# Pacing of the indirect row transfers that the Pool queue issues in dispatch and send-back

A Trainium2 kernel in raw Bass, reviewed for correctness before it was run.

## The reference

~~~python
import numpy as np
import jax
import jax.numpy as jnp
def _softmax(x, axis=-1):
    return jax.nn.softmax(x, axis=axis)
def _gelu(x):
    return jax.nn.gelu(x, approximate=True)
def _silu(x):
    return jax.nn.silu(x)
def _sigmoid(x):
    return jax.nn.sigmoid(x)
def _layernorm(x, axis=-1, eps=1e-05):
    m = jnp.mean(x, axis=axis, keepdims=True)
    v = jnp.var(x, axis=axis, keepdims=True)
    return (x - m) / jnp.sqrt(v + eps)
def _scatter_add(tgt, idx, src, axis=0):
    return tgt.at[idx].add(src)
def _segment_sum(src, seg, n):
    return jax.ops.segment_sum(src, seg, n)
kernel_name = 'mk_seq_postln_d1_jaxref_r8_c46488'
def setup_inputs(seed: int=0):
    np.random.seed(seed)
    _w = jnp.asarray
    def _L0_attn_setup():
        import jax, jax.numpy as jnp
        import numpy as np
        B, L, D_MODEL, D_STATE, D_HIDDEN = (4, 512, 128, 32, 512)
        RMIN, RMAX, MAX_PHASE = (0.8, 0.95, 2.0 * np.pi)
        def _lru_scan(lam, Bu):
            lam_b = jnp.broadcast_to(lam, Bu.shape)
            def comb(a, b):
                return (a[0] * b[0], b[0] * a[1] + b[1])
            _, states = jax.lax.associative_scan(comb, (lam_b, Bu), axis=1)
            return states
        def _reference_tuple_inner(x3d, nu_log, theta_log, B_re, B_im, C_re, C_im, D_mat, W1, W2, res_logit):
            lam = jnp.exp(-jnp.exp(nu_log) + 1j * jnp.exp(theta_log))
            gamma = jnp.sqrt(1.0 - jnp.abs(lam) ** 2)
            Bn = gamma[:, None] * (B_re + 1j * B_im)
            Bu = jnp.einsum('bld,nd->bln', x3d.astype(jnp.complex64), Bn)
            states = _lru_scan(lam.astype(jnp.complex64), Bu)
            y = jnp.einsum('bln,mn->blm', states, C_re + 1j * C_im).real + jnp.einsum('bld,md->blm', x3d, D_mat)
            z = jax.nn.gelu(y @ W1) @ W2
            out = x3d + jax.nn.sigmoid(res_logit) * z
            st = states[:, -1]
            return (out, st)
        key = jax.random.key(seed)
        ks = jax.random.split(key, 10)
        u1 = jax.random.uniform(ks[0], (D_STATE,))
        u2 = jax.random.uniform(ks[1], (D_STATE,))
        nu_log = jnp.log(-0.5 * jnp.log(u1 * (RMAX ** 2 - RMIN ** 2) + RMIN ** 2))
        theta_log = jnp.log(MAX_PHASE * u2)
        B_re = jax.random.normal(ks[2], (D_STATE, D_MODEL)) / np.sqrt(2.0 * D_MODEL)
        B_im = jax.random.normal(ks[3], (D_STATE, D_MODEL)) / np.sqrt(2.0 * D_MODEL)
        C_re = jax.random.normal(ks[4], (D_MODEL, D_STATE)) / np.sqrt(D_STATE)
        C_im = jax.random.normal(ks[5], (D_MODEL, D_STATE)) / np.sqrt(D_STATE)
        D_mat = jax.random.normal(ks[6], (D_MODEL, D_MODEL)) / np.sqrt(D_MODEL)
        W1 = jax.random.normal(ks[7], (D_MODEL, D_HIDDEN)) * np.sqrt(2.0 / D_MODEL)
        W2 = jax.random.normal(ks[8], (D_HIDDEN, D_MODEL)) * np.sqrt(2.0 / D_HIDDEN)
        res_logit = jnp.asarray(-1.0, dtype=jnp.float32)
        x3d = jax.random.normal(ks[9], (B, L, D_MODEL), dtype=jnp.float32)
        return {'x3d': x3d, 'nu_log': nu_log, 'theta_log': theta_log, 'B_re': B_re, 'B_im': B_im, 'C_re': C_re, 'C_im': C_im, 'D_mat': D_mat, 'W1': W1, 'W2': W2, 'res_logit': res_logit}
    _L0_attn_in = _L0_attn_setup()
    def _L0_ffn_setup():
        import jax, jax.numpy as jnp
        import numpy as np
        TOP_K = 2
        key = jax.random.key(seed)
        ks = jax.random.split(key, 6)
        B, S, D, E, H = (4, 256, 128, 8, 512)
        x = jax.random.normal(ks[0], (B, S, D), dtype=jnp.float32)
        Wg = jax.random.normal(ks[1], (D, E), dtype=jnp.float32) * 0.02
        W1 = jax.random.normal(ks[2], (E, D, H), dtype=jnp.float32) * 0.02
        b1 = jnp.zeros((E, H), dtype=jnp.float32)
        W2 = jax.random.normal(ks[3], (E, H, D), dtype=jnp.float32) * 0.02
        b2 = jnp.zeros((E, D), dtype=jnp.float32)
        return {'x': x, 'Wg': Wg, 'W1': W1, 'b1': b1, 'W2': W2, 'b2': b2}
    _L0_ffn_in = _L0_ffn_setup()
    _d = {'L0_attn_x3d': _L0_attn_in['x3d'], 'L0_attn_nu_log': _L0_attn_in['nu_log'], 'L0_attn_theta_log': _L0_attn_in['theta_log'], 'L0_attn_B_re': _L0_attn_in['B_re'], 'L0_attn_B_im': _L0_attn_in['B_im'], 'L0_attn_C_re': _L0_attn_in['C_re'], 'L0_attn_C_im': _L0_attn_in['C_im'], 'L0_attn_D_mat': _L0_attn_in['D_mat'], 'L0_attn_W1': _L0_attn_in['W1'], 'L0_attn_W2': _L0_attn_in['W2'], 'L0_attn_res_logit': _L0_attn_in['res_logit'], 'L0_ffn_Wg': _L0_ffn_in['Wg'], 'L0_ffn_W1': _L0_ffn_in['W1'], 'L0_ffn_b1': _L0_ffn_in['b1'], 'L0_ffn_W2': _L0_ffn_in['W2'], 'L0_ffn_b2': _L0_ffn_in['b2']}
    _x0 = _d['L0_attn_x3d']
    _d['L0_attn_x3d'] = jax.random.normal(jax.random.fold_in(jax.random.key(seed), 1), (16, 256, 128), dtype=_x0.dtype)
    del _x0
    return _d
def reference(L0_attn_x3d, L0_attn_nu_log, L0_attn_theta_log, L0_attn_B_re, L0_attn_B_im, L0_attn_C_re, L0_attn_C_im, L0_attn_D_mat, L0_attn_W1, L0_attn_W2, L0_attn_res_logit, L0_ffn_Wg, L0_ffn_W1, L0_ffn_b1, L0_ffn_W2, L0_ffn_b2):
    def _L0_attn_ref(x3d, nu_log, theta_log, B_re, B_im, C_re, C_im, D_mat, W1, W2, res_logit):
        import jax, jax.numpy as jnp
        import numpy as np
        B, L, D_MODEL, D_STATE, D_HIDDEN = (4, 512, 128, 32, 512)
        RMIN, RMAX, MAX_PHASE = (0.8, 0.95, 2.0 * np.pi)
        def _lru_scan(lam, Bu):
            lam_b = jnp.broadcast_to(lam, Bu.shape)
            def comb(a, b):
                return (a[0] * b[0], b[0] * a[1] + b[1])
            _, states = jax.lax.associative_scan(comb, (lam_b, Bu), axis=1)
            return states
        def _reference_tuple_inner(x3d, nu_log, theta_log, B_re, B_im, C_re, C_im, D_mat, W1, W2, res_logit):
            lam = jnp.exp(-jnp.exp(nu_log) + 1j * jnp.exp(theta_log))
            gamma = jnp.sqrt(1.0 - jnp.abs(lam) ** 2)
            Bn = gamma[:, None] * (B_re + 1j * B_im)
            Bu = jnp.einsum('bld,nd->bln', x3d.astype(jnp.complex64), Bn)
            states = _lru_scan(lam.astype(jnp.complex64), Bu)
            y = jnp.einsum('bln,mn->blm', states, C_re + 1j * C_im).real + jnp.einsum('bld,md->blm', x3d, D_mat)
            z = jax.nn.gelu(y @ W1) @ W2
            out = x3d + jax.nn.sigmoid(res_logit) * z
            st = states[:, -1]
            return (out, st)
        return _reference_tuple_inner(x3d, nu_log, theta_log, B_re, B_im, C_re, C_im, D_mat, W1, W2, res_logit)[0]
    def _L0_ffn_ref(x, Wg, W1, b1, W2, b2):
        import jax, jax.numpy as jnp
        import numpy as np
        TOP_K = 2
        B, S, D = x.shape
        E = Wg.shape[1]
        xf = x.reshape(-1, D)
        T = xf.shape[0]
        logits = xf @ Wg
        probs = jax.nn.softmax(logits, axis=-1)
        weights, indices = jax.lax.top_k(probs, TOP_K)
        cw = jnp.zeros((T, E), dtype=x.dtype).at[jnp.arange(T)[:, None], indices].set(weights)
        out = jnp.zeros_like(xf)
        for e in range(E):
            h = jax.nn.gelu(xf @ W1[e] + b1[e], approximate=False)
            y = h @ W2[e] + b2[e]
            out = out + y * cw[:, e:e + 1]
        return out.reshape(B, S, D)
    x = L0_attn_x3d
    x = _layernorm(x + _L0_attn_ref(x, L0_attn_nu_log, L0_attn_theta_log, L0_attn_B_re, L0_attn_B_im, L0_attn_C_re, L0_attn_C_im, L0_attn_D_mat, L0_attn_W1, L0_attn_W2, L0_attn_res_logit), axis=-1)
    x = _layernorm(x + _L0_ffn_ref(x, L0_ffn_Wg, L0_ffn_W1, L0_ffn_b1, L0_ffn_W2, L0_ffn_b2), axis=-1)
    return x
_drawn_inputs = setup_inputs
def setup_inputs(seed=0):
    import zlib
    import numpy as np
    out = dict(_drawn_inputs(seed))
    spreads = {'L0_ffn_b1': (0.0, 0.8), 'L0_ffn_b2': (0.0, 0.36)}
    factors = {'L0_ffn_W1': 4.673, 'L0_ffn_W2': 4.239}
    for name, (base, spread) in spreads.items():
        noise = np.random.default_rng([zlib.crc32(name.encode()), seed]).standard_normal(out[name].shape)
        drawn = base * np.exp(spread * noise) if base else spread * noise
        out[name] = jnp.asarray(drawn.astype(out[name].dtype))
    for name, factor in factors.items():
        out[name] = (out[name] * factor).astype(out[name].dtype)
    return out
~~~

## The kernel before

This version passed the check below.

Parts that the change does not touch are left out, as marked.

~~~python
from contextlib import ExitStack
import concourse.bass as bass
from concourse import mybir
P = 128
F32 = mybir.dt.float32
F32R = mybir.dt.float32r
U32 = mybir.dt.uint32
I32 = mybir.dt.int32
ALU = mybir.AluOpType
ACT = mybir.ActivationFunctionType
AX_X = mybir.AxisListType.X
D = 128
NS = 32
H = 512
HB = H // P
E = 8
CHUNK = 512
QT = CHUNK // P
ROW = D + 2
EPS = 1e-5
ROUND = 1.5 * 2.0**23
ROUND15 = 1.5 * 2.0**8
TWO_PI = 6.283185
BIG = 3.0e38
SQ = 3
SLOTS = SQ * P
GC = 2
ROUTE3 = 1
PIECES = (0, 6, 10, 13, 16)
FB = 4
YO = 20
def wait(eng, sem, value):
    if isinstance(value, int) and value <= 0:
        return
    eng.wait_ge(sem, value)
def build(nc, x, nu_log, theta_log, B_re, B_im, C_re, C_im, D_mat, W1, W2, res_logit,
          Wg, FW1, fb1, FW2, fb2, out):
    NSEQ, S, _ = x.shape
    T = NSEQ * S
    NCH = T // CHUNK
    NT = T // P
    NG = NCH // GC
    GT = GC * QT
    pairs = [2 * GT * P * (g + 1) for g in range(NG)]
    MT = (pairs[-1] + E * (SLOTS - 1)) // SLOTS
    sure = [-(-(n - E * (SLOTS - 1)) // SLOTS) for n in pairs]
    assert sure[0] <= 0 < sure[1]
    ends = sure[1:-1] + [MT]
    PHASES = len(ends)
    begins = [0] + ends[:-1]
    MMAX = max(b - a for a, b in zip(begins, ends))
    NSL = MT * SLOTS
    CAP = T + SLOTS
    ZROW = E * CAP
    x_t = x.rearrange("b s d -> (b s) d").rearrange("(c q p) d -> c p q d", q=QT, p=P)
    out_t = out.rearrange("b s d -> (b s) d").rearrange("(c q p) d -> c p q d", q=QT, p=P)
    ctx = ExitStack()
    with ctx:
        def sb(name, shape, dt=F32):
            return ctx.enter_context(nc.sbuf_tensor(name, shape, dt))
        def sem(name):
            return ctx.enter_context(nc.semaphore(name))
        slots_d = nc.dram_tensor("slots_d", [ZROW + SLOTS, ROW], F32, kind="Internal").ap()
        results_d = nc.dram_tensor("results_d", [NSL + 2 * T, D], F32, kind="Internal").ap()
        bank = [ctx.enter_context(nc.psum_tensor(f"bank{i}", [P, 512], F32)) for i in range(8)]
        XT_PS, BU_PS, Y_PS, Z_PS, R_PS, LG_PS = bank[0], bank[1], bank[2], bank[5], bank[6], bank[7]
        H_PS = [bank[3], bank[4]]
        XTB_PS, ZB_PS, YB_PS = bank[0], [bank[1], bank[2]], [bank[5], bank[6]]
        ident = sb("ident", [P, P])
        ones = sb("ones", [P, P])
        before = sb("before", [P, P])
        rev = sb("rev", [P, E])
        place = sb("place", [P, 2, NT])
        dump = sb("dump", [P, MT * SQ])
        jio = sb("jio", [P, 2, MMAX])
        restart = sb("restart", [P, E * GT])
        zeros = sb("zeros", [P, SQ * ROW])
        base_e = sb("base_e", [P, 4])
        halves = sb("halves", [P, 4])
        minus = sb("minus", [P, 4])
        epss = sb("epss", [P, 8])
        mhalves = sb("mhalves", [P, 4])
        logs = sb("logs", [P, 4])
        exps = sb("exps", [P, 4])
        negnu = sb("negnu", [P, 1])
        decay = sb("decay", [P, 1])
        om = sb("om", [P, 1])
        gam = sb("gam", [P, 1])
        turn = sb("turn", [P, 4])
        late = sb("late", [P, 4 * CHUNK])
        early = sb("early", [P, max(4 * P + 2 * NS + S, 2 * GT * (2 * E + 1) + 2 * MMAX * E)])
        steps = early[:, 4 * P + 2 * NS:4 * P + 2 * NS + S]
        ph, ph2 = (late[:, n * CHUNK:(n + 1) * CHUNK].rearrange("p (a s) -> p a s", a=2) for n in range(2))
        cs = sb("cs", [P, 2, S])
        tin = sb("tin", [P, S])
        rdec = sb("rdec", [P, 2, S])
        sgl = sb("sgl", [P, 4])
        ball, dm = early[:, 0:P], early[:, P:2 * P]
        cc = early[:, 2 * P:4 * P].rearrange("p (a n) -> p a n", a=2)
        cre, cim = early[:, 4 * P:4 * P + NS], early[:, 4 * P + NS:4 * P + 2 * NS]
        bt_h, bt_l = sb("bt_h", [P, P], F32R), sb("bt_l", [P, P], F32R)
        dt_h, dt_l = sb("dt_h", [P, P], F32R), sb("dt_l", [P, P], F32R)
        wcs = sb("wcs", [P, 2, P])
        wuse = [sb(f"wuse{i}", [P, 4, H], F32R) for i in range(2)]
        w1_h, w1_l, w2_h, w2_l = (wuse[1][:, n, :] for n in range(4))
        wg = sb("wg", [P, E])
        wgc = sb("wgc", [P, E])
        fst = late[:, 2 * CHUNK:4 * CHUNK].rearrange("p (a h) -> p a h", a=2)
        fw = sb("fw", [P, E, 4 * H], F32R)
        fbias = sb("fbias", [P, E, HB + 1])
        buse = sb("buse", [P, 2, HB + 1])
        work = sb("work", [P, max(YO * SLOTS, 11 * CHUNK)])
        pt, ut, qc, qs = (work[:, n * CHUNK:(n + 1) * CHUNK] for n in range(4))
        xr = work[:, 4 * CHUNK:6 * CHUNK].rearrange("p (k q d) -> p k q d", k=2, q=QT)
        xt32 = work[:, 6 * CHUNK:9 * CHUNK].rearrange("p (k n) -> p k n", k=3)
        aw_st = work[:, 9 * CHUNK:11 * CHUNK].rearrange("p (a h) -> p a h", a=2)
        yo = work[:, 0:YO * SLOTS].rearrange("p (m q d) -> p m q d", m=YO, q=SQ)
        xt_h, xt_l = sb("xt_h", [P, 2, CHUNK], F32R), sb("xt_l", [P, 2, CHUNK], F32R)
        y_h, y_l = sb("y_h", [P, CHUNK], F32R), sb("y_l", [P, CHUNK], F32R)
        h32 = sb("h32", [P, 2, CHUNK])
        h_h, h_l = sb("h_h", [P, HB, CHUNK], F32R), sb("h_l", [P, HB, CHUNK], F32R)
        rt = sb("rt", [P, CHUNK])
        st6 = sb("st6", [P, QT, 6])
        mv = sb("mv", [P, QT, 2])
        var_e = sb("var_e", [P, QT])
        nmean = sb("nmean", [P, QT])
        rstd = sb("rstd", [P, NT])
        nmr = sb("nmr", [P, QT])
        rows = sb("rows", [P, 2, NT, ROW])
        bst = rows[0:E, 0].rearrange("p t r -> p (t r)")[:, 0:H + D]
        lg = sb("lg", [P, NT, E])
        m12 = sb("m12", [P, 2, GT])
        s12 = sb("s12", [P, 2, GT])
        n = GT * E
        oh = late[:, 0:2 * n].rearrange("p (k t e) -> p k t e", k=2, e=E)
        lg2, dst = (late[:, i * n:(i + 1) * n].rearrange("p (t e) -> p t e", e=E) for i in (2, 3))
        hits, incl = (late[:, i * n:(i + 1) * n] for i in (4, 5))
        eq, sc = (early[:, i * n:(i + 1) * n].rearrange("p (t e) -> p t e", e=E) for i in range(2))
        dk = sb("dk", [P, 2, GT])
        slot_i = sb("slot_i", [P, 2, NT], U32)
        xin, xex = (early[:, 2 * n + i * GT * (E + 1):2 * n + (i + 1) * GT * (E + 1)] for i in range(2))
        den = sb("den", [P, GT])
        rden = sb("rden", [P, GT])
        cnt = sb("cnt", [P, 2, E])
        filled = sb("filled", [P, NG + 1, E])
        taken = sb("taken", [P, PHASES, E])
        tl = sb("tl", [P, 8, E])
        origin = sb("origin", [P, 2, E + 1])
        at = 2 * n + 2 * GT * (E + 1)
        cmp, cmpd = (early[:, at + i * MMAX * E:at + (i + 1) * MMAX * E].rearrange("p (m e) -> p m e", e=E) for i in range(2))
        ej, rj = sb("ej", [P, MMAX]), sb("rj", [P, MMAX])
        experts = sb("experts", [P, MT], I32)
        first = sb("first", [P, MT], I32)
        tails = sb("tails", [P, E], I32)
        ht_h = [h_h[:, b, 0:SLOTS] for b in range(HB)]
        ht_l = [h_l[:, b, 0:SLOTS] for b in range(HB)]
        xb = late[:, 4 * CHUNK - 2 * SQ * ROW:].rearrange("p (k q r) -> p k q r", k=2, q=SQ)
        xbt_h = [xt_h[:, k, 0:SLOTS] for k in range(2)]
        xbt_l = [xt_l[:, k, 0:SLOTS] for k in range(2)]
        yt = rt
        wslot = sb("wslot", [P, MT * SQ])
        dest = sb("dest", [P, MT * SQ], U32)
        sent = rows[:, 1].rearrange("p t r -> p (t r)")
        def both_results(c):
            home, at = (sent, c) if c < NCH // 2 else (work, c - NCH // 2)
            return home[:, 2 * at * CHUNK:2 * (at + 1) * CHUNK]
        def y01(c):
            return both_results(c).rearrange("p (q k d) -> p k q d", k=2, d=D)
        r3 = late[:, 0:FB * CHUNK].rearrange("p (k q d) -> p k q d", k=FB, q=QT)
        res = fw[:, :, :].rearrange("p e h -> p (e h)")[:, 0:NCH * CHUNK].bitcast(F32).rearrange("p (c q d) -> p c q d", c=NCH, q=QT)
        FQ = FB * QT
        f_st6 = early[:, 0:6 * FQ].rearrange("p (k q n) -> p k q n", k=FB, q=QT)
        f_mv = early[:, 6 * FQ:8 * FQ].rearrange("p (k q n) -> p k q n", k=FB, q=QT)
        f_var, f_nmean, f_rstd, f_nmr = (early[:, n * FQ:(n + 1) * FQ].rearrange("p (k q) -> p k q", k=FB) for n in range(8, 12))
        SUM_PS = [bank[i] for i in (1, 2, 0, 3, 4, 7)]
        names = """zero_ready const_ready par_loaded b_loaded aw_loaded
            exps_ready negnu_ready decay_ready om_ready gam_ready dve_link pool_link ones_ready sig_exp cs_ready
            tables_ready cc_ready setup_t setup_sb w_ready wgm_ready wgc_ready fw_hi fw_lo
            xT_ready xt_sb x_lo bu_ready p_ready u_ready q_ready y_ready y_hi y_lo
            pre_a h_act hh_ready hl_ready z_ready r_ready st_ready mv_ready ve_ready rstd_ready nmr_ready
            rt_ready row0_ready row1_ready lg_ready lg_sb
# ... lines 182 to 191 left out
        GROUP = kept // 3
        assert kept % 3 == 0 and ends[PHASES - 2] <= kept
        dispatched = [sem(f"dispatched{i}") for i in range(NG)]
        returned = [sem(f"returned{i}") for i in range(4)]
        y_loaded = [sem(f"y_loaded{i}") for i in range(NCH)]
        stored = sem("stored")
        NFW = 2 * E
        ROUTING = {GC * g + GC + 1: g for g in range(NG - 1)}
        def pieces(c):
            return range(*PIECES[c:c + 2]) if c + 1 < len(PIECES) else range(0)
        def fw_src(n):
            return FW1[n] if n < E else FW2[n - E].rearrange("(c p) d -> p c d", p=P)
        def fw_stage(n):
            return fst[:, n % 2, :]
        def fw_stage_in(n):
            return fst[:, n % 2, :] if n < E else fst[:, n % 2, :].rearrange("p (c d) -> p c d", c=HB)
        def fw_dst(n, part):
            place = 2 * (n // E) + part
            return fw[:, n % E, place * H:(place + 1) * H]
        def wait_loaded(eng, g, k):
            eng.wait_ge(xb_loaded[k], 8 * (g - k) + 16)
        block = ctx.enter_context(nc.Block())
        @block.sync
        def _(sp):
            def over_states(src):
                return bass.AP(tensor=src.tensor, offset=0, ap=[[0, 4], [1, NS], [1, 1]])
            sp.dma_start(logs[:, 0:1], over_states(theta_log)).then_inc(sm["par_loaded"], 16)
            sp.dma_start(logs[:, 1:2], over_states(nu_log)).then_inc(sm["par_loaded"], 16)
            sp.dma_start(logs[:, 2:3], bass.AP(tensor=res_logit.tensor, offset=0, ap=[[0, P], [1, 1]])).then_inc(sm["par_loaded"], 16)
            for k in range(4):
                sp.dma_start(ball[k * NS:(k + 1) * NS, :], B_re if k in (0, 3) else B_im).then_inc(sm["b_loaded"], 16)
            sp.dma_start(xr[:, 0], x_t[0]).then_inc(xr_loaded[0], 16)
            sp.dma_start(cre[:], C_re).then_inc(sm["b_loaded"], 16)
            sp.dma_start(cim[:], C_im).then_inc(sm["b_loaded"], 16)
            sp.dma_start(dm[:], D_mat).then_inc(sm["b_loaded"], 16)
            sp.dma_start(xr[:, 1], x_t[1]).then_inc(xr_loaded[1], 16)
            sp.dma_start(aw_st[:, 0, :], W1).then_inc(sm["aw_loaded"], 16)
            sp.dma_start(aw_st[:, 1, :].rearrange("p (c d) -> p c d", c=HB),
                         W2.rearrange("(c p) d -> p c d", p=P)).then_inc(sm["aw_loaded"], 16)
            sp.dma_start(wg[:], Wg).then_inc(sm["bias_loaded"], 16)
            sp.dma_start(bst[:, 0:H], fb1).then_inc(sm["bias_loaded"], 16)
            sp.dma_start(bst[:, H:H + D], fb2).then_inc(sm["bias_loaded"], 16)
            def weights(n):
                wait(sp, sm["fw_lo"], n - 1)
                sp.dma_start(fw_stage_in(n), fw_src(n)).then_inc(fst_loaded[n % 2], 16)
            for n in range(2):
                weights(n)
            def zero_rows(row):
                return slots_d[bass.ds(row, SLOTS), :].rearrange("(p q) r -> p (q r)", q=SQ)
            sp.wait_ge(sm["zero_ready"], 1)
            sp.dma_start(zero_rows(ZROW), zeros[:]).then_inc(sm["prefilled"], 16)
            def x_load(c):
                sp.wait_ge(sm["xT_ready"], c - 1)
                sp.dma_start(xr[:, c % 2], x_t[c]).then_inc(xr_loaded[c % 2], 16)
            x_load(2)
            x_load(3)
            for c in range(NCH):
                for n in pieces(c):
                    if n + 2 < NFW:
                        weights(n + 2)
                if c + 4 < NCH:
                    x_load(c + 4)
            sp.wait_ge(sm["fw_lo"], NFW)
            def load(g, k):
                row = sp.value_load(first[0:1, g:g + 1], min_val=0, max_val=ZROW)
                wait(sp, sm["xTb_ready"], g - 1)
                wait(sp, sm["meta_ready"], g - 1)
                sp.dma_start(xb[:, k], slots_d[bass.ds(row, SLOTS), :].rearrange("(p q) r -> p q r", q=SQ)).then_inc(xb_loaded[k], 16)
            def zero_tails():
                sp.wait_ge(sm["tails_ready"], 1)
                for e in range(E):
                    row = sp.value_load(tails[0:1, e:e + 1], min_val=0, max_val=ZROW)
                    sp.dma_start(zero_rows(row), zeros[:]).then_inc(sm["tails_zero"], 16)
            sp.wait_ge(dispatched[0], 16 * 2 * GT)
            for n in range(PHASES):
                if n == PHASES - 1:
                    zero_tails()
                    sp.wait_ge(sm["prefilled"], 16)
                    sp.wait_ge(sm["tails_zero"], 16 * E)
                sp.wait_ge(sm["route_ready"], n + 1)
                sp.wait_ge(dispatched[n + 1], 16 * 2 * GT)
                for g in range(begins[n], ends[n]):
                    load(g, g % 2)
            def results(c):
                src = results_d[NSL:NSL + 2 * T, :].rearrange("(c p j) d -> c p (j d)", c=NCH, p=P)[c]
                sp.dma_start(both_results(c), src).then_inc(y_loaded[c], 16)
            for i in range(3):
                sp.wait_ge(returned[i], 16 * SQ * GROUP)
            sp.wait_ge(returned[3], 16 * SQ * YO)
            for c in range(NCH):
                results(c)
            for c in range(NCH):
                sp.wait_ge(sm["f_res"], c + 1)
                if c == NCH - 1:
                    sp.wait_ge(sm["f_res_last"], 1)
                sp.dma_start(out_t[c], res[:, c]).then_inc(stored, 16)
            sp.wait_ge(stored, 16 * NCH)
        @block.gpsimd
        def _(pool):
            pool.memset(ident[:], 0.0).then_inc(sm["pool_link"], 1)
            pool.memset(base_e[:], 2.718281828459045)
            pool.memset(minus[:], -1.0)
            pool.memset(halves[:], 0.5)
            pool.memset(mhalves[:], -0.5).then_inc(sm["pool_link"], 1)
            pool.iota(steps[:], [[1, S]], base=0, channel_multiplier=0, allow_small_or_imprecise_dtypes=True).then_inc(sm["const_ready"], 1)
            pool.wait_ge(sm["par_loaded"], 16 * 3)
            pool.wait_ge(sm["pool_link"], 2)
            pool.tensor_tensor(exps[:, 0:2], base_e[:, 0:2], logs[:, 0:2], ALU.pow).then_inc(sm["exps_ready"], 1)
            pool.wait_ge(sm["exps_ready"], 1)
            pool.tensor_tensor(negnu[:], exps[:, 1:2], minus[:, 0:1], ALU.mult).then_inc(sm["negnu_ready"], 1)
            pool.wait_ge(sm["negnu_ready"], 1)
            pool.tensor_tensor(decay[:], base_e[:, 0:1], negnu[:], ALU.pow).then_inc(sm["decay_ready"], 1)
            pool.affine_select(out=ident[:], in_=ident[:], compare_op=ALU.not_equal, fill=1.0, base=0,
                               pattern=[[-1, P]], channel_multiplier=1).then_inc(sm["const_ready"], 1)
            pool.wait_ge(sm["om_ready"], 1)
            pool.tensor_tensor(gam[:], om[:], halves[:, 0:1], ALU.pow).then_inc(sm["gam_ready"], 1)
            pool.tensor_tensor(exps[:, 2:3], logs[:, 2:3], minus[:, 0:1], ALU.mult).then_inc(sm["pool_link"], 1)
            pool.wait_ge(sm["pool_link"], 3)
            pool.tensor_tensor(sgl[:, 1:2], base_e[:, 0:1], exps[:, 2:3], ALU.pow).then_inc(sm["sig_exp"], 1)
            pool.memset(zeros[:], 0.0).then_inc(sm["zero_ready"], 1)
            pool.memset(ones[:], 1.0).then_inc(sm["pool_link"], 1)
            pool.memset(taken[:, 0, :], 0.0)
            pool.memset(restart[:], 1.0).then_inc(sm["pool_link"], 1)
            pool.memset(epss[:, 0:4], EPS / 4)
            pool.memset(epss[:, 4:8], EPS).then_inc(sm["ones_ready"], 1)
            pool.wait_ge(sm["pool_link"], 5)
            pool.affine_select(out=before[:], in_=ones[:], compare_op=ALU.is_gt, fill=0.0, base=0,
                               pattern=[[1, P]], channel_multiplier=-1).then_inc(sm["const_ready"], 1)
            pool.iota(rev[:], [[-1, E]], base=E, channel_multiplier=0, allow_small_or_imprecise_dtypes=True)
            for k in range(2):
                pool.iota(place[:, k, :], [[2 * CHUNK, NCH], [2, QT]], base=NSL + k, channel_multiplier=2 * QT, allow_small_or_imprecise_dtypes=True)
                pool.iota(jio[:, k, :], [[(1, SLOTS)[k], MMAX]], base=0, channel_multiplier=0, allow_small_or_imprecise_dtypes=True)
                pool.iota(origin[:, k, :], [[CAP, E + 1]], base=0, channel_multiplier=0, allow_small_or_imprecise_dtypes=True)
            pool.iota(dump[:], [[P, MT * SQ]], base=0, channel_multiplier=1, allow_small_or_imprecise_dtypes=True)
            pool.iota(filled[:, 0, :], [[CAP, E]], base=-1, channel_multiplier=0, allow_small_or_imprecise_dtypes=True)
            pool.memset(restart[:, :].rearrange("p (e t) -> p e t", e=E)[:, :, 0:1], 0.0).then_inc(sm["const_ready"], 1)
            def weights(n):
                pool.wait_ge(fst_loaded[n % 2], 16 * (n // 2 + 1))
                pool.tensor_copy(fw_dst(n, 0), fw_stage(n)).then_inc(sm["fw_hi"], 1)
                pool.wait_ge(sm["fw_hi"], n + 1)
                pool.tensor_tensor(fw_dst(n, 1), fw_stage(n), fw_dst(n, 0).bitcast(F32), ALU.subtract).then_inc(sm["fw_lo"], 1)
            def norm(c):
                pool.wait_ge(sm["mv_ready"], QT * (c + 1))
                wait(pool, sm["row0_ready"], c)
                pool.tensor_tensor(var_e[:], mv[:, :, 1], epss[:, 0:4], ALU.add).then_inc(sm["ve_ready"], 1)
                pool.tensor_tensor(nmean[:], mv[:, :, 0], minus[:], ALU.mult)
                pool.wait_ge(sm["ve_ready"], c + 1)
                pool.tensor_tensor(rstd[:, QT * c:QT * (c + 1)], var_e[:], mhalves[:], ALU.pow).then_inc(sm["rstd_ready"], 1)
                pool.wait_ge(sm["rstd_ready"], c + 1)
                pool.tensor_tensor(nmr[:], nmean[:], rstd[:, QT * c:QT * (c + 1)], ALU.mult).then_inc(sm["nmr_ready"], 1)
            def dispatch(g, half):
                if half == 0:
                    pool.wait_ge(sm["routed"], g + 1)
                    pool.wait_ge(sm["row1_ready"], GC * (g + 1))
                for i in range(GT * g + QT * half, GT * g + QT * (half + 1)):
                    for k in range(2):
                        pool.indirect_dma_start(out=slots_d, out_offset=bass.IndirectOffsetOnAxis(ap=slot_i[:, k, i:i + 1], axis=0),
                                                in_=rows[:, k, i, :], in_offset=None).then_inc(dispatched[g], 16)
            def send_back(g):
                pool.wait_ge(sm["yo_ready"], g + 1)
                for q in range(SQ):
                    pool.indirect_dma_start(out=results_d, out_offset=bass.IndirectOffsetOnAxis(ap=dest[:, SQ * g + q:SQ * g + q + 1], axis=0),
                                            in_=yo[:, g % YO, q, :], in_offset=None).then_inc(returned[min(g // GROUP, 3)], 16)
            for c in range(NCH + 2):
                if c >= 2:
                    norm(c - 2)
                for n in pieces(c):
                    weights(n)
                if c >= GC + 2:
                    dispatch((c - GC - 2) // GC, (c - GC - 2) % GC)
            for half in range(GC):
                dispatch(NG - 1, half)
            for g in range(MT):
                send_back(g)
            def final_norm(c, k):
                pool.wait_ge(sm["f_mv"], QT * c + QT)
                wait(pool, sm["f_res"], c + 1 - FB)
                pool.tensor_tensor(f_var[:, k], f_mv[:, k, :, 1], epss[:, 4:8], ALU.add).then_inc(sm["f_ve"], 1)
                pool.tensor_tensor(f_nmean[:, k], f_mv[:, k, :, 0], minus[:], ALU.mult)
                pool.wait_ge(sm["f_ve"], c + 1)
                pool.tensor_tensor(f_rstd[:, k], f_var[:, k], mhalves[:], ALU.pow).then_inc(sm["f_rstd"], 1)
                pool.wait_ge(sm["f_rstd"], c + 1)
                pool.tensor_tensor(f_nmr[:, k], f_nmean[:, k], f_rstd[:, k], ALU.mult).then_inc(sm["f_nmr"], 1)
            for c in range(NCH):
                final_norm(c, c % FB)
        @block.scalar
        def _(act):
            def x_copy(c):
                act.wait_ge(sm["xT_ready"], c + 1)
                wait(act, sm["r_ready"], c - 2)
                act.copy(xt32[:, c % 3, :], XT_PS[:])
                wait(act, sm["y_ready"], c - 1)
                act.copy(xt_h[:, c % 2, :], XT_PS[:]).then_inc(sm["xt_sb"], 1)
            def rows_of(c):
                act.wait_ge(sm["nmr_ready"], c + 1)
                for q in range(QT):
                    i = QT * c + q
                    last = act.activation(rows[:, 0, i, 0:D], R_PS[:, q * D:(q + 1) * D], ACT.Identity, bias=nmr[:, q:q + 1], scale=rstd[:, i:i + 1])
                last.then_inc(sm["row0_ready"], 1)
                act.wait_ge(sm["row0_ready"], c + 1)
                act.copy(rows[:, 1, QT * c:QT * (c + 1), 0:D], rows[:, 0, QT * c:QT * (c + 1), 0:D]).then_inc(sm["row1_ready"], 1)
            def y_high(c):
                act.wait_ge(sm["y_ready"], c + 1)
                wait(act, sm["pre_a"], HB * c)
                act.copy(y_h[:], Y_PS[:]).then_inc(sm["y_hi"], 1)
            def x_high(g, k):
                act.wait_ge(sm["xTb_ready"], g + 1)
                wait(act, sm["preb_ready"], HB * (g - 1))
                act.copy(xbt_h[k], XTB_PS[:, 0:SLOTS]).then_inc(sm["xb_hi"], 1)
            def chunk(c):
                for b in range(HB):
                    n = HB * c + b
                    act.wait_ge(sm["pre_a"], n + 1)
                    wait(act, sm["hl_ready"], n - 1)
                    act.activation(h32[:, b % 2, :], H_PS[b % 2][:], ACT.Gelu_apprx_tanh).then_inc(sm["h_act"], 1)
                    act.wait_ge(sm["h_act"], n + 1)
                    wait(act, sm["z_ready"], n + 1 - HB)
                    act.copy(h_h[:, b, :], h32[:, b % 2, :]).then_inc(sm["hh_ready"], 1)
                    if b == 1 and c + 2 < NCH:
                        x_copy(c + 2)
                if c + 1 < NCH:
                    y_high(c + 1)
                if c >= 2:
                    rows_of(c - 2)
                if c in ROUTING:
                    softmax_exp(ROUTING[c])
                    act.preload_act_table_set("gelu_apprx_tanh_and_others")
            def softmax_exp(g):
                act.wait_ge(sm["xin_ready"], g + 1)
                n = GT * (E + 1)
                act.activation(xex[:, 0:n], xin[:, 0:n], ACT.Exp).then_inc(sm["xex_ready"], 1)
            act.wait_ge(sm["b_loaded"], 16 * 7)
            for a, b, src, sign in ((0, 0, cre, 1.0), (0, 1, cim, -1.0), (1, 0, cim, -1.0), (1, 1, cre, -1.0)):
                places = cc[:, a, :].rearrange("p (r b n) -> p r b n", r=2, b=2)[:, :, b, :]
                act.activation(places, src[:, :].rearrange("p (a n) -> p a n", a=1).to_broadcast([P, 2, NS]),
                               ACT.Copy, scale=sign).then_inc(sm["cc_ready"], 1)
            x_copy(0)
            act.wait_ge(sm["tables_ready"], 1)
            act.activation(cs[:, :, :].rearrange("p a s -> p (a s)"), ph[:, :, :].rearrange("p a s -> p (a s)"),
                           ACT.Sin, scale=TWO_PI).then_inc(sm["cs_ready"], 1)
            x_copy(1)
            act.preload_act_table_set("gelu_apprx_tanh_and_others")
            y_high(0)
            for c in range(NCH):
                chunk(c)
            act.preload_act_table_set("gelu_and_others")
            def evacuate(g, k):
                act.wait_ge(sm["zb_ready"], HB * (g + 1))
                wait(act, sm["yT_ready"], g)
                act.activation(yt[:, 0:SLOTS], ZB_PS[k][:, 0:SLOTS], ACT.Identity,
                               bias=buse[:, k, HB:HB + 1]).then_inc(sm["yt_ready"], 1)
            def step(g, k, now, prev, nxt, far, nth):
                if prev and not now:
                    evacuate(g - 1, 1 - k)
                if now:
                    act.wait_ge(sm["w2use_ready"], g + 1)
                    for b in range(HB):
                        act.wait_ge(sm["preb_ready"], HB * g + (b + 1))
                        wait(act, sm["hbl_ready"], HB * g + (b - 1))
                        act.activation(h32[:, b % 2, 0:SLOTS], H_PS[b % 2][:, 0:SLOTS], ACT.Gelu,
                                       bias=buse[:, k, b:b + 1]).then_inc(sm["gelu_b"], 1)
                        if b % 2 == 0:
                            act.wait_ge(sm["gelu_b"], HB * g + (b + 1))
                            wait(act, sm["zb_ready"], HB * g + (b + 1 - HB))
                            act.copy(ht_h[b], h32[:, b % 2, 0:SLOTS]).then_inc(sm["hbh_ready"], 1)
                        if b == 1 and prev:
                            evacuate(g - 1, 1 - k)
                        if b == 1 and nxt:
                            x_high(g + 1, 1 - k)
                if prev:
                    act.wait_ge(sm["yT_ready"], g)
                    act.wait_ge(sm["meta_ready"], g)
                    for q in range(SQ):
                        i = (g - 1) * SQ + q
                        w = wslot[:, i:i + 1] if isinstance(i, int) else wslot[:, bass.ds(i, 1)]
                        last = act.activation(row_of_yo(g - 1, q), YB_PS[1 - k][:, q * D:(q + 1) * D], ACT.Copy, scale=w)
                    last.then_inc(sm["yo_ready"], 1)
            def row_of_yo(g, q):
                if isinstance(g, int):
                    return yo[:, g % YO, q, :]
                return yo[:, bass.ds(g % YO, 1), q, :].rearrange("p a d -> p (a d)")
            def second_exp():
                softmax_exp(NG - 1)
                act.preload_act_table_set("gelu_and_others")
            x_high(0, 0)
            rows_of(NCH - 2)
            def sent_back(i):
                return lambda: act.wait_ge(returned[i], 16 * SQ * GROUP)
            walk(act, MT, step, {ROUTE3: lambda: act.wait_ge(sm["rt_ready"], NCH),
                                 ROUTE3 + 1: lambda: rows_of(NCH - 1), ROUTE3 + 3: second_exp,
                                 **{YO + 1 + GROUP * i: sent_back(i) for i in range(3)}})
            def final_apply(c, k):
                act.wait_ge(sm["f_nmr"], c + 1)
                for q in range(QT if c < NCH - 1 else QT // 2):
                    last = act.activation(res[:, c, q, :], r3[:, k, q, :], ACT.Identity, bias=f_nmr[:, k, q:q + 1], scale=f_rstd[:, k, q:q + 1])
                last.then_inc(sm["f_res"], 1)
            for c in range(NCH):
                final_apply(c, c % FB)
        @block.vector
        def _(dve):
            chain = [0]
            def link(ins):
                chain[0] += 1
                ins.then_inc(sm["dve_link"], 1)
                dve.wait_ge(sm["dve_link"], chain[0])
            dve.wait_ge(sm["exps_ready"], 1)
            link(dve.tensor_scalar(turn[:, 0:1], exps[:, 0:1], 0.15915494309189535, None, ALU.mult))
            link(dve.tensor_scalar(turn[:, 1:2], turn[:, 0:1], ROUND, -ROUND, ALU.add, ALU.add))
            link(dve.tensor_tensor(turn[:, 0:1], turn[:, 0:1], turn[:, 1:2], ALU.subtract))
            link(dve.tensor_scalar(turn[:, 2:3], turn[:, 0:1], ROUND15, -ROUND15, ALU.add, ALU.add))
            link(dve.tensor_tensor(turn[:, 3:4], turn[:, 0:1], turn[:, 2:3], ALU.subtract))
            dve.wait_ge(sm["decay_ready"], 1)
# ... lines 504 to 653 left out
            def route_tiles(n):
# ... lines 655 to 670 left out
                link(dve.tensor_reduce(rj[:, 0:M], cmpd[:, 0:M, :], AX_X, ALU.add))
                dve.tensor_scalar(experts[:, a:b], ej[:, 0:M], float(E - 1), None, ALU.min)
                link(dve.scalar_tensor_tensor(out=rj[:, 0:M], in0=rj[:, 0:M], scalar=origin[:, 1, 0:1], in1=jio[:, 1, 0:M], op0=ALU.add, op1=ALU.add))
                dve.tensor_scalar(first[:, a:b], rj[:, 0:M], float(ZROW), None, ALU.min).then_inc(sm["route_ready"], 1)
                if not tail:
                    link(dve.tensor_scalar(use, under, -1.0, float(M), ALU.mult, ALU.add))
                    link(dve.scalar_tensor_tensor(out=use, in0=use, scalar=0.0, in1=left, op0=ALU.max, op1=ALU.min))
                    link(dve.tensor_tensor(taken[:, n + 1, :], taken[:, n, :], use, ALU.add))
            turn_in(0)
# ... lines 680 to 712 left out
            def meta(g, k):
                i = SQ * g
                cut = (lambda t: t[:, i:i + SQ]) if isinstance(g, int) else (lambda t: t[:, bass.ds(i, SQ)])
                wait_loaded(dve, g, k)
                dve.tensor_tensor(cut(dest), xb[:, k, :, D], cut(dump), ALU.max)
# ... lines 718 to 797 left out
        def _(pe):
# ... lines 799 to 884 left out
            def xt(g, k):
                wait_loaded(pe, g, k)
                wait(pe, sm["xb_lo"], g)
                for q in range(SQ):
                    last = pe.transpose(XTB_PS[:, q * P:(q + 1) * P], xb[:, k, q, 0:D], ident[:])
                last.then_inc(sm["xTb_ready"], 1)
# ... lines 891 to 894 left out
            def step(g, k, now, prev, nxt, far, nth):
# ... lines 896 to 898 left out
                if prev:
                    pe.wait_ge(sm["yt_ready"], g)
                    wait(pe, sm["yo_ready"], g - 2)
                    for q in range(SQ):
                        last = pe.transpose(YB_PS[1 - k][:, q * D:(q + 1) * D], yt[:, q * P:(q + 1) * P], ident[:])
                    last.then_inc(sm["yT_ready"], 1)
# ... lines 905 to 948 left out
_INS = ["L0_attn_x3d", "L0_attn_nu_log", "L0_attn_theta_log", "L0_attn_B_re", "L0_attn_B_im", "L0_attn_C_re",
        "L0_attn_C_im", "L0_attn_D_mat", "L0_attn_W1", "L0_attn_W2", "L0_attn_res_logit",
        "L0_ffn_Wg", "L0_ffn_W1", "L0_ffn_b1", "L0_ffn_W2", "L0_ffn_b2"]
_OUTS = [((16, 256, 128), "float32")]
def kernel(**inputs):
# ... lines 954 to 959 left out
    for name in _INS:
# ... lines 961 to 963 left out
        args.append(nc.dram_tensor(f"in_{name}_dram", a.shape, _mybir.dt.from_np(a.dtype), kind="ExternalInput").ap())
    for i, (shape, dtype) in enumerate(_OUTS):
        dt = _mybir.dt.from_np(_np.dtype(dtype))
        args.append(nc.dram_tensor(f"out_{i}_dram", shape, dt, kind="ExternalOutput").ap())
# ... lines 968 to 971 left out
~~~

## The change

The change bounds how many indirect DMAs the Pool engine keeps outstanding while it scatters routed rows into `slots_d` and expert results into `results_d`. A constant `AHEAD = 2` sets the distance. Before each transfer, Pool waits until the group's own completion semaphore has advanced to within that distance of the transfer's index. Existing semaphores are reused, and the consumers' waits and the data layout stay as they were.

~~~diff
--- before.py
+++ after.py
@@ -27,8 +27,9 @@
 GC = 2
 ROUTE3 = 1
 PIECES = (0, 6, 10, 13, 16)
 FB = 4
+AHEAD = 2
 YO = 20
 def wait(eng, sem, value):
     if isinstance(value, int) and value <= 0:
         return
@@ -344,13 +345,16 @@
                     pool.wait_ge(sm["routed"], g + 1)
                     pool.wait_ge(sm["row1_ready"], GC * (g + 1))
                 for i in range(GT * g + QT * half, GT * g + QT * (half + 1)):
                     for k in range(2):
+                        wait(pool, dispatched[g], 16 * (2 * (i - GT * g) + k - AHEAD))
                         pool.indirect_dma_start(out=slots_d, out_offset=bass.IndirectOffsetOnAxis(ap=slot_i[:, k, i:i + 1], axis=0),
                                                 in_=rows[:, k, i, :], in_offset=None).then_inc(dispatched[g], 16)
             def send_back(g):
                 pool.wait_ge(sm["yo_ready"], g + 1)
                 for q in range(SQ):
+                    part = min(g // GROUP, 3)
+                    wait(pool, returned[part], 16 * (SQ * (g - GROUP * part) + q - AHEAD))
                     pool.indirect_dma_start(out=results_d, out_offset=bass.IndirectOffsetOnAxis(ap=dest[:, SQ * g + q:SQ * g + q + 1], axis=0),
                                             in_=yo[:, g % YO, q, :], in_offset=None).then_inc(returned[min(g // GROUP, 3)], 16)
             for c in range(NCH + 2):
                 if c >= 2:
~~~

## The check

The check is the build for the chip, then a run in the instruction-level simulator with its race detector on. The run must end, and the outputs must be finite and agree with the reference within bounds. The ways it can end:

A. it passes
B. a data race: two accesses to the same memory (SBUF, PSUM or DRAM) that nothing orders, a PSUM bank conflict among them
C. a semaphore race: a wait that different increments can meet, or an increment or clear that is not ordered with a wait and can change what the wait sees
D. deadlock or hang: instructions wait on each other for ever, whether the build finds the cycle, the simulator stops, or the run times out
E. NaN or inf turns up in an output or on the way
F. wrong values: finite, but they differ from the reference by more than the check allows
G. a read of memory that was never written or still holds another tile's data, or an access out of bounds
H. the build refuses the kernel: no space, an operand or instruction that the hardware rules do not allow, or a check of the builder such as low-precision accumulation
I. the chip stops the program with an error

## The review, before the run

The change touches only Pool's instruction stream. It adds waits on `dispatched[g]` and `returned[part]`, which were previously waited on only by other engines and only at their full counts.

**Sizes.** T = 4096, so NCH = 8, NG = 4 and GT = 8. MT = (8192 + 8·383)//384 = 29. `ends` is [3, 9, 29]. The consumer waits `16 * SQ * GROUP` and `16 * SQ * YO` imply kept = 9 and GROUP = 3.

**Wait values in dispatch.** The transfer index in a group is j = 2·(i − GT·g) + k, from 0 to 15 over the two halves. The wait is 16·(j − 2). For j = 0, 1, 2 it is not positive, and `wait` returns early. For j = 3 to 15 it asks for 16 to 208. At that point 16·j has been issued, so the value is reachable.

**Wait values in send_back.** Parts 0 to 2 carry nine transfers each and part 3 carries 60. The index SQ·(g − GROUP·part) + q restarts at 0 in each part. The first three waits of each part are skipped, and the largest is 16·57 of 960.

**Deadlock.** Each wait needs only earlier transfers from Pool itself, and those finish without any other engine. Pool reaches later `norm`, `weights` and `send_back` calls later, but nothing it waits for depends on those calls. No cycle appears.

**Data ordering.** `rows`, `slot_i`, `yo` and `dest` have the same producers and waits as before. SP still waits for `16 * 2 * GT` on `dispatched`. ACT still waits for `16 * SQ * GROUP` on `returned` before reusing `yo`. Those are totals, so the consumers lose no ordering. No buffer, bank, shape or dtype changes, and values do not change. All new arguments are Python integers.

**The semaphore waits themselves deserve the least trust.** At j = 3, three DMAs (0, 1 and 2) have been issued on `dispatched[g]`, with nothing ordering their completions. Pool then waits for 16 out of a possible 48. DMA 0 can satisfy it, but so can DMA 1, DMA 2, or a mixture of partial increments.

At j = 4 the wait is for 32 out of 64, so any two of the four can meet it. The same holds up to 208 out of 240, and again in `send_back`. The wait therefore does not identify which transfers have landed.

The Trainium skill's "DMA: Bandwidth & Descriptors" says that completions are not FIFO per issuing engine. It also says that when DMAs in flight share a semaphore, a later one's increments can fill the count meant for an earlier one. It advises one semaphore per in-flight slot. Sharing the Pool queue therefore does not remove the ambiguity.

The rest of the kernel avoids this form:
- `xr_loaded`, `fst_loaded` and `xb_loaded` are split by parity. A new load on one is issued only after the previous load on it was consumed.
- `y_loaded` has one semaphore per chunk, although all those loads leave from SP.
- `returned` is split into four, so that every wait on it is for a total.
- `par_loaded`, `b_loaded`, `tails_zero` and `stored` are waited on, in the code shown, only at their totals.

The new waits are the first visible partial-count waits on a semaphore with several unordered DMAs outstanding.

No data depends on which transfer finished, so the throttle would be numerically harmless. A checker that examines only memory accesses would accept it. A race detector that examines semaphores should object at the first such wait, in `dispatch(0, 0)` at j = 3. `AHEAD` rotating semaphores, each waited on at its exact count, would give a bounded depth without the ambiguity.

Chances: A 20%, B 2%, C 73%, D 2%, E 0.5%, F 0.5%, G 0.5%, H 1%, I 0.5%.

Forecast: C.

## The result

The version failed with a semaphore race.

~~~text
SemaphoreRace: Pool (I-867) waits for semaphore $193 dispatched0 >= 16, which can be met by Pool (I-858) (incremented it to 16) and also by Pool (I-864) (incremented it to 48): on hardware the wait may pass after either.
~~~

## The repair

A later version passed the same check. Against the failing version:

~~~diff
--- before.py
+++ after.py
@@ -22,19 +22,18 @@
 ROUND15 = 1.5 * 2.0**8
 TWO_PI = 6.283185
 BIG = 3.0e38
 SQ = 3
 SLOTS = SQ * P
 GC = 2
 ROUTE3 = 1
 PIECES = (0, 6, 10, 13, 16)
 FB = 4
-AHEAD = 2
 YO = 20
 def wait(eng, sem, value):
     if isinstance(value, int) and value <= 0:
         return
     eng.wait_ge(sem, value)
 def build(nc, x, nu_log, theta_log, B_re, B_im, C_re, C_im, D_mat, W1, W2, res_logit,
           Wg, FW1, fb1, FW2, fb2, out):
     NSEQ, S, _ = x.shape
     T = NSEQ * S
@@ -186,20 +185,20 @@
             zb_ready yt_ready yT_ready yo_ready
             f_sum f_r f_st f_mv f_ve f_rstd f_nmr f_res f_res_last""".split()
         sm = {n: sem(n) for n in names}
         xr_loaded = [sem(f"xr_loaded{i}") for i in range(2)]
         fst_loaded = [sem(f"fst_loaded{i}") for i in range(2)]
         xb_loaded = [sem(f"xb_loaded{i}") for i in range(2)]
         kept = MT - YO
         GROUP = kept // 3
         assert kept % 3 == 0 and ends[PHASES - 2] <= kept
-        dispatched = [sem(f"dispatched{i}") for i in range(NG)]
-        returned = [sem(f"returned{i}") for i in range(4)]
+        dispatched = [[sem(f"dispatched{i}_{k}") for k in range(2)] for i in range(NG)]
+        returned = [[sem(f"returned{i}_{q}") for q in range(SQ)] for i in range(4)]
         y_loaded = [sem(f"y_loaded{i}") for i in range(NCH)]
         stored = sem("stored")
         NFW = 2 * E
         ROUTING = {GC * g + GC + 1: g for g in range(NG - 1)}
         def pieces(c):
             return range(*PIECES[c:c + 2]) if c + 1 < len(PIECES) else range(0)
         def fw_src(n):
             return FW1[n] if n < E else FW2[n - E].rearrange("(c p) d -> p c d", p=P)
         def fw_stage(n):
@@ -257,34 +256,37 @@
                 row = sp.value_load(first[0:1, g:g + 1], min_val=0, max_val=ZROW)
                 wait(sp, sm["xTb_ready"], g - 1)
                 wait(sp, sm["meta_ready"], g - 1)
                 sp.dma_start(xb[:, k], slots_d[bass.ds(row, SLOTS), :].rearrange("(p q) r -> p q r", q=SQ)).then_inc(xb_loaded[k], 16)
             def zero_tails():
                 sp.wait_ge(sm["tails_ready"], 1)
                 for e in range(E):
                     row = sp.value_load(tails[0:1, e:e + 1], min_val=0, max_val=ZROW)
                     sp.dma_start(zero_rows(row), zeros[:]).then_inc(sm["tails_zero"], 16)
-            sp.wait_ge(dispatched[0], 16 * 2 * GT)
+            for k in range(2):
+                sp.wait_ge(dispatched[0][k], 16 * GT)
             for n in range(PHASES):
                 if n == PHASES - 1:
                     zero_tails()
                     sp.wait_ge(sm["prefilled"], 16)
                     sp.wait_ge(sm["tails_zero"], 16 * E)
                 sp.wait_ge(sm["route_ready"], n + 1)
-                sp.wait_ge(dispatched[n + 1], 16 * 2 * GT)
+                for k in range(2):
+                    sp.wait_ge(dispatched[n + 1][k], 16 * GT)
                 for g in range(begins[n], ends[n]):
                     load(g, g % 2)
             def results(c):
                 src = results_d[NSL:NSL + 2 * T, :].rearrange("(c p j) d -> c p (j d)", c=NCH, p=P)[c]
                 sp.dma_start(both_results(c), src).then_inc(y_loaded[c], 16)
-            for i in range(3):
-                sp.wait_ge(returned[i], 16 * SQ * GROUP)
-            sp.wait_ge(returned[3], 16 * SQ * YO)
+            for q in range(SQ):
+                for i in range(3):
+                    sp.wait_ge(returned[i][q], 16 * GROUP)
+                sp.wait_ge(returned[3][q], 16 * YO)
             for c in range(NCH):
                 results(c)
             for c in range(NCH):
                 sp.wait_ge(sm["f_res"], c + 1)
                 if c == NCH - 1:
                     sp.wait_ge(sm["f_res_last"], 1)
                 sp.dma_start(out_t[c], res[:, c]).then_inc(stored, 16)
             sp.wait_ge(stored, 16 * NCH)
         @block.gpsimd
@@ -340,28 +342,28 @@
                 pool.tensor_tensor(rstd[:, QT * c:QT * (c + 1)], var_e[:], mhalves[:], ALU.pow).then_inc(sm["rstd_ready"], 1)
                 pool.wait_ge(sm["rstd_ready"], c + 1)
                 pool.tensor_tensor(nmr[:], nmean[:], rstd[:, QT * c:QT * (c + 1)], ALU.mult).then_inc(sm["nmr_ready"], 1)
             def dispatch(g, half):
                 if half == 0:
                     pool.wait_ge(sm["routed"], g + 1)
                     pool.wait_ge(sm["row1_ready"], GC * (g + 1))
                 for i in range(GT * g + QT * half, GT * g + QT * (half + 1)):
                     for k in range(2):
-                        wait(pool, dispatched[g], 16 * (2 * (i - GT * g) + k - AHEAD))
+                        wait(pool, dispatched[g][k], 16 * (i - GT * g))
                         pool.indirect_dma_start(out=slots_d, out_offset=bass.IndirectOffsetOnAxis(ap=slot_i[:, k, i:i + 1], axis=0),
-                                                in_=rows[:, k, i, :], in_offset=None).then_inc(dispatched[g], 16)
+                                                in_=rows[:, k, i, :], in_offset=None).then_inc(dispatched[g][k], 16)
             def send_back(g):
                 pool.wait_ge(sm["yo_ready"], g + 1)
+                part = min(g // GROUP, 3)
                 for q in range(SQ):
-                    part = min(g // GROUP, 3)
-                    wait(pool, returned[part], 16 * (SQ * (g - GROUP * part) + q - AHEAD))
+                    wait(pool, returned[part][q], 16 * (g - GROUP * part))
                     pool.indirect_dma_start(out=results_d, out_offset=bass.IndirectOffsetOnAxis(ap=dest[:, SQ * g + q:SQ * g + q + 1], axis=0),
-                                            in_=yo[:, g % YO, q, :], in_offset=None).then_inc(returned[min(g // GROUP, 3)], 16)
+                                            in_=yo[:, g % YO, q, :], in_offset=None).then_inc(returned[part][q], 16)
             for c in range(NCH + 2):
                 if c >= 2:
                     norm(c - 2)
                 for n in pieces(c):
                     weights(n)
                 if c >= GC + 2:
                     dispatch((c - GC - 2) // GC, (c - GC - 2) % GC)
             for half in range(GC):
                 dispatch(NG - 1, half)
@@ -474,19 +476,22 @@
                 if isinstance(g, int):
                     return yo[:, g % YO, q, :]
                 return yo[:, bass.ds(g % YO, 1), q, :].rearrange("p a d -> p (a d)")
             def second_exp():
                 softmax_exp(NG - 1)
                 act.preload_act_table_set("gelu_and_others")
             x_high(0, 0)
             rows_of(NCH - 2)
             def sent_back(i):
-                return lambda: act.wait_ge(returned[i], 16 * SQ * GROUP)
+                def all_back():
+                    for q in range(SQ):
+                        act.wait_ge(returned[i][q], 16 * GROUP)
+                return all_back
             walk(act, MT, step, {ROUTE3: lambda: act.wait_ge(sm["rt_ready"], NCH),
                                  ROUTE3 + 1: lambda: rows_of(NCH - 1), ROUTE3 + 3: second_exp,
                                  **{YO + 1 + GROUP * i: sent_back(i) for i in range(3)}})
             def final_apply(c, k):
                 act.wait_ge(sm["f_nmr"], c + 1)
                 for q in range(QT if c < NCH - 1 else QT // 2):
                     last = act.activation(res[:, c, q, :], r3[:, k, q, :], ACT.Identity, bias=f_nmr[:, k, q:q + 1], scale=f_rstd[:, k, q:q + 1])
                 last.then_inc(sm["f_res"], 1)
             for c in range(NCH):
~~~

## Which parts matter

Each of these was run through the same check:

- the repair without its part at lines 31 to 31 (from `AHEAD = 2`) of the failing version: passed the check

## Why

The fault is in the two added waits. They ask a shared semaphore for a partial count while several transfers that increment it are in flight.

In `dispatch`, number a group's transfers j = 2·(i − GT·g) + k. The line `wait(pool, dispatched[g], 16 * (2 * (i - GT * g) + k - AHEAD))` then asks for 16·(j − 2). For j = 0, 1 and 2 the value is not positive, and the helper returns without emitting a wait. Three indirect DMAs therefore go out, each with `.then_inc(dispatched[g], 16)`.

At j = 3 (i − GT·g = 1, k = 1) Pool waits for 16. Three transfers worth 48 in total may be outstanding, and nothing orders their completions.

The message fits this count. Within group 0 only j = 3 asks for 16, so I-867 is that wait. I-858 brought the semaphore to 16 and I-864 brought it to 48. In the simulated order those are the first and third completions. Either transfer's increment alone could satisfy a wait for 16, so the wait does not say which one landed.

Later waits have the same form, up to 208 wanted of 240 issued at j = 15. In `send_back`, `16 * (SQ * (g - GROUP * part) + q - AHEAD)` does the same on `returned[part]`. The tool printed a single report, so nothing shows how it would judge those waits.

The old consumers did not have this problem. SP's `16 * 2 * GT` and ACT's `16 * SQ * GROUP` are totals, which only all the transfers together can reach. That version passed.

The repair works in two linked parts:

- **One semaphore per lane.** `dispatched[i][k]` has two lanes and `returned[i][q]` has SQ = 3.
- **Exact waits.** `wait(pool, dispatched[g][k], 16 * (i - GT * g))` asks for everything issued so far on that lane. `wait(pool, returned[part][q], 16 * (g - GROUP * part))` does the same.

When Pool issues the next transfer on a lane, none is open on that lane. Each wait is then met by one definite set of increments. This cures the ambiguity rather than hiding it: pacing remains, at two transfers in flight within a dispatch group and three within a return part. Across a group or part boundary the new semaphores start at zero, so the old lanes may overlap the new ones.

The consumer edits follow from the split. SP now waits for `16 * GT` on both lanes, which adds up to the former 16·2·GT. The `returned` waits in SP and ACT become `16 * GROUP` and `16 * YO` per lane. They keep the old totals and do not themselves remove the race.

Deleting `AHEAD = 2` has nothing to do with it: the repair that keeps that line passed. Moving `part` out of the inner loop is tidying.

A smaller way back is to drop both waits, which gives the earlier version that passed, without pacing. Setting `AHEAD` to 0 would make every wait exact but allow one transfer at a time within a group or return part; not run.

The evidence does not settle whether the `send_back` waits alone would have been refused, or why the message names I-864 and not the transfer between it and I-858.

## On a chip

In the code shown, no data depends on the new waits: `rows`, `slots_d`, `yo` and `results_d` are still guarded by waits for full totals, so a throttle that passes early lets older transfers stay open longer than planned, and can leave more of them open at once. The ambiguity itself is real on hardware, since the Trainium skill's "DMA: Bandwidth & Descriptors" says that increments of a later DMA can fill a count meant for an earlier one on a shared semaphore. No chip run is shown.

## The review in hindsight

The review was right, and it placed the fault at the wait the tool reported. The deciding step was to list what could satisfy the first emitted wait: "At j = 3, three DMAs (0, 1 and 2) have been issued on `dispatched[g]`, with nothing ordering their completions. Pool then waits for 16 out of a possible 48." The 16 and the 48 both appear in the tool's message.

It also separated two questions that are easily merged. It found that no buffer lost its ordering, which argues against a data race or wrong values. It then asked separately whether the semaphore value identifies a transfer.

Its proposed remedy, rotating semaphores "each waited on at its exact count", is the shape of the repair that passed, though the repair uses three lanes rather than two in `send_back`. No real flaw shows in the path to the verdict.

## What to carry to other kernels

When a change adds a wait in the middle of a run of DMAs, compare the wanted value with everything already issued on that semaphore. If more has been issued than is wanted while several of the transfers are still open, different transfers may meet the wait, even when all leave from one queue and no data depends on it. To bound the depth, give each in-flight lane its own semaphore and wait for all that was issued on that lane; in the repair the consumers then wait on every lane. A wait for the grand total on a shared semaphore does not have this ambiguity; the version before the change used such waits and passed.
